# A change to a kernel

A Trainium2 kernel in Tile for eight cores. Each change is traced through the code before it is run; then its result is given, and at the end why.

## The inputs

From the reference program:

~~~python
kernel_name = 'mk_recurrent_d1_jaxref_r4_aa4fe6'
_drawn_inputs = setup_float32
def setup_float32(seed: int=0):
    np.random.seed(seed)
    _w = jnp.asarray
    def _L0_attn_setup():
        import jax, jax.numpy as jnp
        import numpy as np
        D_MODEL = 512
        N_HEADS = 16
        SEQ_LEN = 512
        BATCH = 2
        BIAS_MAX = 8.0
        def alibi_bias(n_heads, seq_len, dtype):
            pos = jnp.arange(1 - seq_len, 1, dtype=dtype)
            m = jnp.arange(1, n_heads + 1, dtype=dtype) * (BIAS_MAX / n_heads)
            slopes = 1.0 / 2.0 ** m
            return pos[None, :] * slopes[:, None]
        key = jax.random.key(0)
        k1, k2, k3 = jax.random.split(key, 3)
        s = 1.0 / np.sqrt(D_MODEL)
        x = jax.random.normal(k1, (BATCH, SEQ_LEN, D_MODEL), dtype=jnp.float32)
        Wqkv = jax.random.normal(k2, (3 * D_MODEL, D_MODEL), dtype=jnp.float32) * s
        b_qkv = jnp.zeros((3 * D_MODEL,), dtype=jnp.float32)
        Wout = jax.random.normal(k3, (D_MODEL, D_MODEL), dtype=jnp.float32) * s
        b_out = jnp.zeros((D_MODEL,), dtype=jnp.float32)
        return {'x': x, 'Wqkv': Wqkv, 'b_qkv': b_qkv, 'Wout': Wout, 'b_out': b_out}
    _L0_attn_in = _L0_attn_setup()
    def _L0_ffn_setup():
        import jax, jax.numpy as jnp
        import numpy as np
        DIM = 512
        HIDDEN = 2048
        NUM_EXPERTS = 2
        BATCH, SEQ = (4, 256)
        key = jax.random.key(0)
        k1, k2, k3, k4 = jax.random.split(key, 4)
        x = jax.random.normal(k1, (BATCH, SEQ, DIM), dtype=jnp.float32)
        w_router = jax.random.normal(k2, (NUM_EXPERTS, DIM), dtype=jnp.float32) * (1.0 / np.sqrt(DIM))
        w_fc = jax.random.normal(k3, (NUM_EXPERTS, HIDDEN, DIM), dtype=jnp.float32) * (1.0 / np.sqrt(DIM))
        w_proj = jax.random.normal(k4, (NUM_EXPERTS, DIM, HIDDEN), dtype=jnp.float32) * (1.0 / np.sqrt(HIDDEN))
        return {'x': x, 'w_router': w_router, 'w_fc': w_fc, 'w_proj': w_proj}
    _L0_ffn_in = _L0_ffn_setup()
    _d = {'L0_attn_x': _L0_attn_in['x'], 'L0_attn_Wqkv': _L0_attn_in['Wqkv'], 'L0_attn_b_qkv': _L0_attn_in['b_qkv'], 'L0_attn_Wout': _L0_attn_in['Wout'], 'L0_attn_b_out': _L0_attn_in['b_out'], 'L0_ffn_w_router': _L0_ffn_in['w_router'], 'L0_ffn_w_fc': _L0_ffn_in['w_fc'], 'L0_ffn_w_proj': _L0_ffn_in['w_proj']}
    _x0 = _d['L0_attn_x']
    _d['L0_attn_x'] = jax.random.normal(jax.random.fold_in(jax.random.key(0), 1), (8, 512, 512), dtype=_x0.dtype)
    del _x0
    return _d
def setup_float32(seed=0):
    import zlib
    import numpy as np
    out = dict(_drawn_inputs(seed))
    spreads = {'L0_attn_b_qkv': (0.0, 0.1), 'L0_attn_b_out': (0.0, 0.1)}
    factors = {}
    for name, (base, spread) in spreads.items():
        noise = np.random.default_rng([zlib.crc32(name.encode()), seed]).standard_normal(out[name].shape)
        drawn = base * np.exp(spread * noise) if base else spread * noise
        out[name] = jnp.asarray(drawn.astype(out[name].dtype))
    for name, factor in factors.items():
        out[name] = (out[name] * factor).astype(out[name].dtype)
    return out
def setup_inputs():
    return {k: jnp.asarray(v).astype(jnp.bfloat16) for k, v in setup_float32(0).items()}
~~~

## The kernel

This version passes the check below.

~~~python
import numpy as np
import concourse.bass as bass
from concourse import mybir
from concourse.kernels.custom_comms.operand import get_peer_info
from concourse.libnrt import PhysicalAddress
from concourse.replica_groups import logical_to_physical_core_id
BF = mybir.dt.bfloat16
F32 = mybir.dt.float32
F16 = mybir.dt.float16
I32 = mybir.dt.int32
ACT = mybir.ActivationFunctionType
ALU = mybir.AluOpType
AX = mybir.AxisListType
ET = mybir.EngineType
H = 16
NS = 640
def input_shard_spec():
    return {"L0_attn_x": (("core_a", "core_b", "hbm"), None, None)}
def _qwidth(h):
    return 128 if h < 2 else 256 if h < 4 else 512
def _exp_pieces():
    cols, table = {}, []
    for h in range(H):
        slope = 2.0 ** (-(h + 1) * 0.5)
        R = _qwidth(h)
        for kt in range(4):
            for a in range(0, 512, R):
                if a + R <= 128 * kt:
                    continue
                cols[h, kt, a] = len(table)
                k = 128 * kt + np.arange(128)
                table.append(slope * (k - (a + R / 2)))
    return cols, np.stack(table, 1).astype(np.float32)
TBLK = {0: [0, 4], 1: [0, 1, 3, 4], 2: [0, 1, 2, 3, 4], 3: [0, 1, 2, 3, 4]}
def kernel(tc, ins, outs):
    nc = tc.nc
    x, wqkv, bqkv = ins["L0_attn_x"], ins["L0_attn_Wqkv"], ins["L0_attn_b_qkv"]
    wout, bout = ins["L0_attn_Wout"], ins["L0_attn_b_out"]
    wr, wfc, wproj = ins["L0_ffn_w_router"], ins["L0_ffn_w_fc"], ins["L0_ffn_w_proj"]
    out = outs[0]
    V, S, G, PE = nc.vector, nc.scalar, nc.gpsimd, nc.tensor
    ecols, etab = _exp_pieces()
    NE = etab.shape[1]
    p = np.arange(128)
    tok = p[:, None] + 128 * np.arange(4)[None, :]
    blk = p[:, None] + 128 * np.arange(5)[None, :]
    thr = np.tile(np.array([[128.0, 256.0, 384.0]]), (128, 1))
    f32c = np.concatenate([etab, 639.0 - tok, blk, thr], 1).astype(np.float32)
    f16c = np.concatenate([np.eye(128), (p[:, None] < p[None, :])], 1).astype(np.float16)
    f32d = nc.inline_tensor(f32c, name="f32c")
    f16d = nc.inline_tensor(f16c, name="f16c")
    from contextlib import ExitStack
    with ExitStack() as st:
        cst = st.enter_context(tc.sbuf_pool(name="cst", bufs=1))
        wrk = st.enter_context(tc.sbuf_pool(name="wrk", bufs=2))
        psum = st.enter_context(tc.psum_pool(name="psum", bufs=1))
        def ps(tag, bufs, dtype=F32, shape=(128, 512)):
            return psum.tile(list(shape), dtype, name=tag, tag=tag, bufs=bufs)
        x_sb = cst.tile([128, 4, 512], BF, name="x_sb")
        for t in range(4):
            nc.sync.dma_start(out=x_sb[:, t, :], in_=x[0, t * 128 : (t + 1) * 128, :])
        fc = cst.tile([128, f32c.shape[1]], F32, name="fc")
        hc = cst.tile([128, f16c.shape[1]], F16, name="hc")
        bqk = cst.tile([8, 128], BF, name="bqk")
        wr2 = cst.tile([2, 512], BF, name="wr2")
        brow = cst.tile([1, 1024], BF, name="brow")
        S.dma_start(out=wr2[:], in_=wr[:, :])
        S.dma_start(out=hc[:], in_=f16d[:, :])
        S.dma_start(out=fc[:], in_=f32d[:, :])
        G.dma_start(out=bqk[:], in_=bqkv[0:1024].rearrange("(t p) -> t p", p=128))
        G.dma_start(out=brow[:, 0:512], in_=bqkv[1024:1536].unsqueeze(0))
        G.dma_start(out=brow[:, 512:1024], in_=bout[:].unsqueeze(0))
        ebias = fc[:, 0:NE]
        c639 = fc[:, NE : NE + 4]
        cblk = fc[:, NE + 4 : NE + 9]
        cthr = fc[:, NE + 9 : NE + 12]
        id16 = hc[:, 0:128]
        tri16 = hc[:, 128:256]
        epst = cst.tile([128, 1], F32, name="epst")
        V.memset(epst[:], 1e-5)
        warm = cst.tile([128, 512], BF, name="warm")
        V.memset(warm[:], 0.0)
        wact = cst.tile([128, 1], F32, name="wact")
        S.activation(out=wact[:], in_=epst[:], func=ACT.Sqrt)
        idb = cst.tile([128, 128], BF, name="idb")
        G.memset(idb[:], 1.0)
        G.affine_select(out=idb[:], in_=idb[:], pattern=[[1, 128]], compare_op=ALU.is_equal, fill=0.0, base=0, channel_multiplier=-1)
        pm = cst.tile([2, 128], BF, name="pm")
        G.memset(pm[:], 1.0)
        G.affine_select(out=pm[:], in_=pm[:], pattern=[[0, 128]], compare_op=ALU.is_ge, fill=-1.0, base=0, channel_multiplier=-1)
        ones16 = cst.tile([128, 128], F16, name="ones16")
        G.memset(ones16[:], 1.0)
        onesb = cst.tile([128, 128], BF, name="onesb")
        G.memset(onesb[:], 1.0)
        zrow = cst.tile([128, 512], BF, name="zrow")
        G.memset(zrow[:], 0.0)
        woT = cst.tile([128, 4, 512], BF, name="woT")
        wfT = cst.tile([128, 2 * 4 * 2048], BF, name="wfT")
        wpT = cst.tile([128, 2 * 16 * 512], BF, name="wpT")
        xs = cst.tile([128, 4, NS], BF, name="xs")
        qT = [cst.tile([128, 512], BF, name=f"qT{g}") for g in range(4)]
        kT = [cst.tile([128, 512], BF, name=f"kT{g}") for g in range(4)]
        v_sb = cst.tile([128, 4, 512], BF, name="v_sb")
        s_sb = cst.tile([128, 4, 512], BF, name="s_sb")
        ctxT = [cst.tile([128, 512], BF, name=f"ctxT{g}") for g in range(4)]
        ppT = [cst.tile([128, 512], BF, name=f"ppT{b}") for b in range(5)]
        hw = cst.tile([128, 4], F32, name="hw")
        early = late = cst
        dpool = st.enter_context(tc.tile_pool(name="dram", bufs=1, space=bass.MemoryType.DRAM))
        xs_d = dpool.tile([NS, 512], BF, name="xs_d")
        r0 = cst.tile([128, 4096], BF, name="r0", tag="r0")
        r1 = cst.tile([128, 4096], BF, name="r1", tag="r1")
        wqT = [v.rearrange("p (k n) -> p k n", k=4) for v in (r0[:, 0:2048], r0[:, 2048:4096], r1[:, 0:2048])]
        xnTa = r1[:, 2048:4096].rearrange("p (k n) -> p k n", k=4)
        for i in (2, 1, 0):
            nc.sync.dma_start_transpose(out=wqT[i], in_=wqkv[i * 512 : (i + 1) * 512, :])
        wf4 = wfT[:].rearrange("p (e k n) -> p e k n", e=2, k=4)
        wp4 = wpT[:].rearrange("p (e j n) -> p e j n", e=2, j=16)
        def load_fc(e):
            for q in range(4):
                r = slice(q * 512, q * 512 + 512)
                nc.sync.dma_start_transpose(out=wf4[:, e, :, r], in_=wfc[e, r, :])
        def load_proj(e):
            for q in range(4):
                r = slice(q * 512, q * 512 + 512)
                nc.sync.dma_start_transpose(out=wp4[:, e, q * 4 : q * 4 + 4, :], in_=wproj[e, :, r])
        load_fc(0)
        xn = early.tile([128, 4, 512], BF, name="xn")
        mv = early.tile([128, 4, 2], F32, name="mv")
        rstd = early.tile([128, 4], F32, name="rstd")
        for i in range(10):
            w = ps("av", 2)
            PE.matmul(w[:], lhsT=warm[:, 0:128], rhs=warm[:], start=True, stop=True)
        wdp = ps("av", 2)
        PE.matmul(wdp[:], lhsT=pm[:], rhs=wr2[:], start=True, stop=True)
        wd = early.tile([128, 512], F32, name="wd")
        S.copy(out=wd[:], in_=wdp[:])
        for t in range(4):
            st6 = wrk.tile([128, 6], F32, name="st6")
            V.bn_stats(out=st6[:], in_=x_sb[:, t, :])
            V.bn_aggr(out=mv[:, t, :], in_=st6[:])
            S.activation(out=rstd[:, t : t + 1], in_=mv[:, t, 1:2], func=ACT.Sqrt, bias=epst[:])
            V.reciprocal(out=rstd[:, t : t + 1], in_=rstd[:, t : t + 1])
            V.tensor_scalar(
                out=xn[:, t, :], in0=x_sb[:, t, :], scalar1=mv[:, t, 0:1], scalar2=rstd[:, t : t + 1],
                op0=ALU.subtract, op1=ALU.mult,
            )
            tp = ps("hp", 2, BF)
            for k in range(4):
                PE.transpose(tp[:, k * 128 : (k + 1) * 128], xn[:, t, k * 128 : (k + 1) * 128], idb[:])
            S.copy(out=xnTa[:, :, t * 128 : (t + 1) * 128], in_=tp[:].rearrange("p (k q) -> p k q", k=4))
        dl = early.tile([128, 4], F32, name="dl")
        for t in range(4):
            junk = wrk.tile([128, 512], F32, name="th")
            V.scalar_tensor_tensor(
                out=junk[:], in0=x_sb[:, t, :], scalar=mv[:, t, 0:1], in1=wd[:], op0=ALU.subtract, op1=ALU.mult,
                accum_out=dl[:, t : t + 1],
            )
        V.tensor_tensor(out=dl[:], in0=dl[:], in1=rstd[:], op=ALU.mult)
        e0 = early.tile([128, 4], F16, name="e0")
        V.tensor_scalar(out=e0[:], in0=dl[:], scalar1=0.0, scalar2=None, op0=ALU.is_ge)
        ne0 = early.tile([128, 4], F32, name="ne0")
        V.tensor_scalar(out=ne0[:], in0=dl[:], scalar1=0.0, scalar2=None, op0=ALU.is_lt)
        rp = ps("av", 2)
        for t in range(4):
            for tt in range(t + 1):
                PE.matmul(
                    rp[:, t : t + 1], lhsT=tri16 if tt == t else ones16[:], rhs=e0[:, tt : tt + 1], start=tt == 0, stop=tt == t
                )
        for tt in range(4):
            PE.matmul(rp[:, 4:5], lhsT=ones16[:], rhs=e0[:, tt : tt + 1], start=tt == 0, stop=tt == 3)
        sc = early.tile([128, 5], F32, name="sc")
        V.tensor_tensor(out=sc[:, 0:4], in0=ne0[:], in1=c639, op=ALU.mult)
        V.tensor_tensor(out=sc[:, 0:4], in0=sc[:, 0:4], in1=rp[:, 0:4], op=ALU.add)
        V.tensor_tensor(out=sc[:, 4:5], in0=cblk[:, 0:1], in1=rp[:, 4:5], op=ALU.add)
        sci = early.tile([128, 5], I32, name="sci")
        V.tensor_copy(out=sci[:], in_=sc[:])
        eo = early.tile([128, 3], F32, name="eo")
        V.tensor_scalar(out=eo[:], in0=cthr, scalar1=rp[:, 4:5], scalar2=8192.0, op0=ALU.is_ge, op1=ALU.mult)
        eoi = cst.tile([128, 3], I32, name="eoi")
        V.tensor_copy(out=eoi[:], in_=eo[:])
        sc16 = early.tile([128, 4], F16, name="sc16")
        V.tensor_copy(out=sc16[:], in_=sc[:, 0:4])
        scat = []
        for t in range(5):
            scat.append(G.indirect_dma_start(
                out=xs_d[:, :], out_offset=bass.IndirectOffsetOnAxis(ap=sci[:, t : t + 1], axis=0),
                in_=xn[:, t, :] if t < 4 else zrow[:], in_offset=None,
            ))
        for i in range(5):
            for j in range(i):
                tc.declare_no_dep(scat[i].ins, scat[j].ins, reason="every slot is written once")
        S.activation(out=wact[:], in_=rstd[:, 3:4], func=ACT.Exp)
        bps = ps("av", 2, BF)
        PE.transpose(bps[:, 0:8], bqk[:], idb[0:8, 0:8])
        bqkT = cst.tile([128, 8], F32, name="bqkT")
        V.tensor_copy(out=bqkT[:], in_=bps[:, 0:8])
        bvb = cst.tile([128, 512], BF, name="bvb")
        bob = cst.tile([128, 512], BF, name="bob")
        bb = ps("av", 2)
        PE.matmul(bb[:], lhsT=onesb[0:1, :], rhs=brow[:, 0:512], start=True, stop=True)
        S.copy(out=bvb[:], in_=bb[:])
        for t in range(4):
            a = ps("av", 2)
            for k in range(4):
                PE.matmul(a[:], lhsT=xnTa[:, k, t * 128 : (t + 1) * 128], rhs=wqT[2][:, k, :], start=k == 0, stop=k == 3)
            V.tensor_tensor(out=v_sb[:, t, :], in0=a[:], in1=bvb[:], op=ALU.add)
        def qk(g):
            for which, dst in ((0, qT), (1, kT)):
                a = ps("hp", 2)
                o = g * 128
                for k in range(4):
                    PE.matmul(a[:], lhsT=wqT[which][:, k, o : o + 128], rhs=xnTa[:, k, :], start=k == 0, stop=k == 3)
                bc = bqkT[:, which * 4 + g : which * 4 + g + 1]
                if which == 0:
                    S.activation(out=dst[g][:], in_=a[:], func=ACT.Identity, bias=bc)
                else:
                    V.tensor_scalar(out=dst[g][:], in0=a[:], scalar1=bc, scalar2=None, op0=ALU.add)
        scale = 32.0 ** -0.5
        pts = {}
        def scores(g, kt):
            q0 = 128 * kt
            pt = late.tile([128, 4, 512 - q0], BF, name=f"pt{kt}", bufs=2)
            sp = ps("s", 1, F32, (128, 4, 512))
            for i in range(4):
                r = slice(32 * i, 32 * i + 32)
                PE.matmul(sp[:, i, q0:512], lhsT=kT[g][r, q0 : q0 + 128], rhs=qT[g][r, q0:512], start=True, stop=True)
            for i in range(4):
                h = 4 * g + i
                R = _qwidth(h)
                for a in range(0, 512, R):
                    lo, hi = max(a, q0), a + R
                    if hi <= lo:
                        continue
                    c = ecols[h, kt, a]
                    S.activation(
                        out=pt[:, i, lo - q0 : hi - q0], in_=sp[:, i, lo:hi], func=ACT.Exp, bias=ebias[:, c : c + 1], scale=scale
                    )
            G.affine_select(
                out=pt[:, :, 0:128], in_=pt[:, :, 0:128], pattern=[[0, 4], [1, 128]], compare_op=ALU.is_ge, fill=0.0,
                base=0, channel_multiplier=-1,
            )
            pts[g, kt] = pt
        def av(g):
            cp = ps("av", 2)
            dp = ps("av", 2)
            for kt in range(4):
                for i in range(4):
                    r = slice(32 * i, 32 * i + 32)
                    PE.matmul(dp[r, 128 * kt : 512], lhsT=onesb[:, 0:32], rhs=pts[g, kt][:, i, :], start=kt == 0, stop=kt == 3, tile_position=(0, 32 * i))
            for kt in range(4):
                for i in range(4):
                    h = 4 * g + i
                    r = slice(32 * i, 32 * i + 32)
                    PE.matmul(cp[r, 128 * kt : 512], lhsT=v_sb[:, kt, h * 32 : h * 32 + 32], rhs=pts[g, kt][:, i, :], start=kt == 0, stop=kt == 3, tile_position=(0, 32 * i))
            rec = wrk.tile([128, 512], F32, name="rec")
            V.reciprocal(out=rec[:], in_=dp[:])
            V.tensor_tensor(out=ctxT[g][:], in0=cp[:], in1=rec[:], op=ALU.mult)
        lbuf = []
        def late_s():
            if len(lbuf) % 4 == 0:
                lbuf.append(ps("s", 1, F32, (128, 4, 512)))
            else:
                lbuf.append(lbuf[-1])
            return lbuf[-1][:, (len(lbuf) - 1) % 4, :]
        def outproj(t):
            a = late_s()
            for g in range(4):
                PE.matmul(a[:], lhsT=ctxT[g][:, t * 128 : (t + 1) * 128], rhs=woT[:, g, :], start=g == 0, stop=g == 3)
            V.tensor_tensor(out=s_sb[:, t, :], in0=a[:], in1=bob[:], op=ALU.add)
            V.tensor_scalar(out=s_sb[:, t, :], in0=s_sb[:, t, :], scalar1=hw[:, t : t + 1], scalar2=None, op0=ALU.mult)
        qk(0)
        scores(0, 0)
        qk(1)
        scores(0, 1)
        qk(2)
        scores(0, 2)
        qk(3)
        scores(0, 3)
        nc.sync.dma_start_transpose(out=xs[:, :, :], in_=xs_d[:, :])
        load_proj(0)
        load_fc(1)
        load_proj(1)
        nc.sync.dma_start_transpose(out=woT[:, :, :], in_=wout[:, :])
        scores(1, 0)
        scores(1, 1)
        scb = early.tile([128, 4, 128], F16, name="scb")
        G.tensor_copy(out=scb[:], in_=sc16[:].unsqueeze(2).to_broadcast([128, 4, 128]))
        def unpermuter():
            ab = early.tile([128, 4], F32, name="ab")
            V.tensor_scalar(out=ab[:], in0=dl[:], scalar1=-1.0, scalar2=None, op0=ALU.mult)
            V.tensor_tensor(out=ab[:], in0=ab[:], in1=dl[:], op=ALU.min)
            S.activation(out=ab[:], in_=ab[:], func=ACT.Exp)
            V.tensor_scalar(out=ab[:], in0=ab[:], scalar1=2.0, scalar2=2.0, op0=ALU.mult, op1=ALU.add)
            V.reciprocal(out=hw[:], in_=ab[:])
            bb = ps("av", 2)
            PE.matmul(bb[:], lhsT=onesb[0:1, :], rhs=brow[:, 512:1024], start=True, stop=True)
            S.copy(out=bob[:], in_=bb[:])
            srp = ps("av", 2)
            for t in range(4):
                PE.matmul(srp[:, t * 128 : (t + 1) * 128], lhsT=scb[:, t, :], rhs=id16, start=True, stop=True)
            srow = early.tile([128, 512], F16, name="srow")
            V.tensor_copy(out=srow[:], in_=srp[:])
            for b in range(5):
                V.tensor_scalar(out=ppT[b][:], in0=srow[:], scalar1=cblk[:, b : b + 1], scalar2=None, op0=ALU.is_equal)
        big = cst
        recv = []
        for i in range(4):
            rt = cst.tile([128, 4096 if i < 2 else 3584], BF, name=f"r{i}", tag=f"r{i}")[:, 0:3584]
            recv.append(rt.rearrange("p (r d) -> p r d", r=7) if i < 2 else rt.rearrange("p (r t d) -> p r t d", r=7, t=2))
        eoff = {0: 0, 4: 8192}
        for i, b in enumerate((1, 2, 3)):
            eoff[b] = nc.values_load(
                eoi[0:1, i : i + 1], engines=[ET.PE], min_val=0, max_val=8192,
                skip_runtime_bounds_check_because="a comparison result times 8192",
            )
        ysb, asb, yps = {}, {}, {}
        for b in range(5):
            ysb[b] = late.tile([128, 512], BF, name=f"y{b}")
        def fcg(b, jg, act=False):
            if jg == 0:
                asb[b] = late.tile([128, 16, 128], BF, name="a_sb", bufs=2)
            hp = ps("hp", 2)
            for jj in range(4):
                j = jg * 4 + jj
                for k in range(4):
                    PE.matmul(
                        hp[:, jj * 128 : (jj + 1) * 128], lhsT=wfT[:, bass.ds(eoff[b] + (k * 2048 + j * 128), 128)],
                        rhs=xs[:, k, b * 128 : (b + 1) * 128], start=k == 0, stop=k == 3,
                    )
            hv = hp[:].rearrange("p (j q) -> p j q", j=4)
            lr = wrk.tile([128, 4, 128], BF, name="lr")
            lm = wrk.tile([128, 4, 128], BF, name="lm")
            if act:
                S.activation(out=lr[:], in_=hv, func=ACT.Abs, scale=0.5)
            else:
                V.tensor_scalar(out=lr[:], in0=hv, scalar1=0.5, scalar2=None, op0=ALU.mult)
            V.tensor_tensor(out=lm[:], in0=hv, in1=lr[:], op=ALU.max)
            G.tensor_tensor(out=asb[b][:, jg * 4 : jg * 4 + 4, :], in0=lm[:], in1=lm[:], op=ALU.mult)
        def proj(b, j0, j1, c0=0, c1=512):
            if j0 == 0:
                yps[b, c0] = ps("av", 2)
            yp = yps[b, c0]
            for j in range(j0, j1):
                PE.matmul(yp[:, 0 : c1 - c0], lhsT=asb[b][:, j, :], rhs=wpT[:, bass.ds(eoff[b] + (j * 512 + c0), c1 - c0)], start=j == 0, stop=j == 15)
            if j1 == 16:
                V.tensor_copy(out=ysb[b][:, c0:c1], in_=yp[:, 0 : c1 - c0])
        ot = {}
        def gate(gp, t, c0, c1, o):
            n = c1 - c0
            th = wrk.tile([128, 512], F32, name="th")
            S.activation(out=th[:, 0:n], in_=gp[:, c0:c1], func=ACT.Tanh, scale=hw[:, t : t + 1])
            u = wrk.tile([128, 512], BF, name="u")
            V.scalar_tensor_tensor(out=u[:, 0:n], in0=th[:, 0:n], scalar=1.0, in1=gp[:, c0:c1], op0=ALU.add, op1=ALU.mult)
            V.tensor_tensor(out=u[:, 0:n], in0=u[:, 0:n], in1=s_sb[:, t, c0:c1], op=ALU.mult)
            V.tensor_tensor(out=o, in0=u[:, 0:n], in1=x_sb[:, t, c0:c1], op=ALU.add)
        def unperm(gp, t, blocks, first, last, c0=0, c1=512):
            for n, b in enumerate(blocks):
                PE.matmul(
                    gp[:, c0:c1], lhsT=ppT[b][:, t * 128 : (t + 1) * 128], rhs=ysb[b][:, c0:c1],
                    start=first and n == 0, stop=last and n == len(blocks) - 1,
                )
        def combine(t):
            gp = late_s()
            unperm(gp, t, TBLK[t], True, True)
            ot[t] = late.tile([128, 512], BF, name=f"o{t}")
            gate(gp, t, 0, 512, ot[t][:])
        fcg(0, 0)
        fcg(0, 1)
        scores(1, 2)
        fcg(0, 2)
        fcg(0, 3)
        scores(1, 3)
        av(0)
        unpermuter()
        proj(0, 0, 8)
        scores(2, 0)
        proj(0, 8, 16)
        fcg(4, 0)
        fcg(4, 1)
        scores(2, 1)
        fcg(4, 2)
        fcg(4, 3)
        scores(2, 2)
        av(1)
        scores(2, 3)
        proj(4, 0, 8)
        scores(3, 0)
        proj(4, 8, 16)
        fcg(1, 0)
        fcg(1, 1)
        scores(3, 1)
        fcg(1, 2)
        fcg(1, 3)
        scores(3, 2)
        av(2)
        scores(3, 3)
        proj(1, 0, 16)
        fcg(3, 0)
        fcg(3, 1)
        fcg(3, 2)
        fcg(3, 3)
        av(3)
        proj(3, 0, 16)
        pid = nc.sync.partition_id()
        with tc.collective(replica_groups=[list(range(8))], shared_outs=recv, sems=4) as cc:
            def send(i):
                for arm in tc.SwitchCoreId([ET.Pool], n=128):
                    rank = arm.logical % 8
                    base = arm.logical - rank
                    if rank == 0:
                        total = 0
                        for r in range(1, 8):
                            src = PhysicalAddress.from_phys(logical_to_physical_core_id(base + r, arm.node_id_4), node_id=arm.node_id_4)
                            total += bin(get_peer_info(src, arm.pa).peer_dma_mask).count("1")
                        cc.wait_entry_barrier(synchronizes=[recv[i]])
                        cc.wait_inc(cc.sems[i], total, acquire=[recv[i]])
                    else:
                        dst = PhysicalAddress.from_phys(logical_to_physical_core_id(base, arm.node_id_4), node_id=arm.node_id_4)
                        pi = get_peer_info(arm.pa, dst)
                        cc.remote_dma(
                            recv[i][:, rank - 1], ot[i][:], remote_sem=cc.sems[i], pid=pi.peer_pid,
                            routing_id=pi.peer_routing_id, dma_engine_mask=pi.peer_dma_mask,
                        )
            def store(i):
                with tc.If(pid == 0):
                    if i < 2:
                        ts = slice(i * 128, (i + 1) * 128)
                        nc.sync.dma_start(out=out[0, ts, :], in_=ot[i][:])
                        nc.sync.dma_start(out=out[1:8, ts, :].rearrange("r p d -> p r d"), in_=recv[i])
                    else:
                        cs = slice(256 * (i - 2), 256 * (i - 1))
                        nc.sync.dma_start(out=out[0, 256:512, cs].rearrange("(t p) d -> p t d", p=128), in_=ot[i][:])
                        for t in (2, 3):
                            nc.sync.dma_start(out=out[1:8, t * 128 : t * 128 + 128, cs].rearrange("r p d -> p r d"), in_=recv[i][:, :, t - 2, :])
            outproj(0)
            outproj(1)
            fcg(2, 0, True)
            combine(0)
            send(0)
            fcg(2, 1, True)
            outproj(2)
            outproj(3)
            combine(1)
            store(0)
            send(1)
            fcg(2, 2, True)
            fcg(2, 3, True)
            gp = {(t, c0): late_s() for c0 in (0, 256) for t in (2, 3)}
            for c0 in (0, 256):
                for t in (2, 3):
                    unperm(gp[t, c0], t, (0, 1, 3, 4), True, False, c0, c0 + 256)
            store(1)
            for i, c0, c1 in ((2, 0, 256), (3, 256, 512)):
                ot[i] = late.tile([128, 2, 256], BF, name=f"o{i}")
            proj(2, 0, 16, 0, 256)
            proj(2, 0, 16, 256, 512)
            for i, c0, c1 in ((2, 0, 256), (3, 256, 512)):
                for t in (2, 3):
                    unperm(gp[t, c0], t, (2,), False, True, c0, c1)
                    gate(gp[t, c0], t, c0, c1, ot[i][:, t - 2, :])
                send(i)
            store(2)
            store(3)
~~~

## The check

Each version is built for the chip and then run in the instruction-level simulator with its race detector on. The run must end, and the outputs must be finite and agree with the reference within bounds. A version can fail by a data race, a semaphore race, a deadlock, NaN or inf, wrong values, a read of memory that it has not written, or a refusal by the build. The simulator fills memory that was never written with NaN and refuses most reads of bytes that still belong to an earlier tile. Tile gives a tile its slot at its first write; tiles of one tag take their slots in the order in which the code first writes them, while other ready work may be reordered; a deadlock over slots is found when the kernel is built.

## Change 1, to the kernel above

~~~diff
--- before.py
+++ after.py
@@ -58,18 +58,32 @@
             return psum.tile(list(shape), dtype, name=tag, tag=tag, bufs=bufs)
         x_sb = cst.tile([128, 4, 512], BF, name="x_sb")
         for t in range(4):
-            nc.sync.dma_start(out=x_sb[:, t, :], in_=x[0, t * 128 : (t + 1) * 128, :])
+            (nc.sync if t % 2 == 0 else S).dma_start(out=x_sb[:, t, :], in_=x[0, t * 128 : (t + 1) * 128, :])
         fc = cst.tile([128, f32c.shape[1]], F32, name="fc")
         hc = cst.tile([128, f16c.shape[1]], F16, name="hc")
         bqk = cst.tile([8, 128], BF, name="bqk")
         wr2 = cst.tile([2, 512], BF, name="wr2")
         brow = cst.tile([1, 1024], BF, name="brow")
-        S.dma_start(out=wr2[:], in_=wr[:, :])
-        S.dma_start(out=hc[:], in_=f16d[:, :])
-        S.dma_start(out=fc[:], in_=f32d[:, :])
+        idb = cst.tile([128, 128], BF, name="idb")
+        pm = cst.tile([2, 128], BF, name="pm")
+        ones16 = cst.tile([128, 128], F16, name="ones16")
+        onesb = cst.tile([128, 128], BF, name="onesb")
+        zrow = cst.tile([128, 512], BF, name="zrow")
+        sched = tc.manual_schedule(engines={ET.PE, ET.Pool})
+        sched.__enter__()
+        G.dma_start(out=wr2[:], in_=wr[:, :])
         G.dma_start(out=bqk[:], in_=bqkv[0:1024].rearrange("(t p) -> t p", p=128))
+        G.memset(pm[:], 1.0)
+        G.affine_select(out=pm[:], in_=pm[:], pattern=[[0, 128]], compare_op=ALU.is_ge, fill=-1.0, base=0, channel_multiplier=-1)
+        G.memset(idb[:], 1.0)
+        G.affine_select(out=idb[:], in_=idb[:], pattern=[[1, 128]], compare_op=ALU.is_equal, fill=0.0, base=0, channel_multiplier=-1)
         G.dma_start(out=brow[:, 0:512], in_=bqkv[1024:1536].unsqueeze(0))
+        G.dma_start(out=hc[:], in_=f16d[:, :])
+        G.dma_start(out=fc[:], in_=f32d[:, :])
         G.dma_start(out=brow[:, 512:1024], in_=bout[:].unsqueeze(0))
+        G.memset(onesb[:], 1.0)
+        G.memset(ones16[:], 1.0)
+        G.memset(zrow[:], 0.0)
         ebias = fc[:, 0:NE]
         c639 = fc[:, NE : NE + 4]
         cblk = fc[:, NE + 4 : NE + 9]
@@ -82,18 +96,6 @@
         V.memset(warm[:], 0.0)
         wact = cst.tile([128, 1], F32, name="wact")
         S.activation(out=wact[:], in_=epst[:], func=ACT.Sqrt)
-        idb = cst.tile([128, 128], BF, name="idb")
-        G.memset(idb[:], 1.0)
-        G.affine_select(out=idb[:], in_=idb[:], pattern=[[1, 128]], compare_op=ALU.is_equal, fill=0.0, base=0, channel_multiplier=-1)
-        pm = cst.tile([2, 128], BF, name="pm")
-        G.memset(pm[:], 1.0)
-        G.affine_select(out=pm[:], in_=pm[:], pattern=[[0, 128]], compare_op=ALU.is_ge, fill=-1.0, base=0, channel_multiplier=-1)
-        ones16 = cst.tile([128, 128], F16, name="ones16")
-        G.memset(ones16[:], 1.0)
-        onesb = cst.tile([128, 128], BF, name="onesb")
-        G.memset(onesb[:], 1.0)
-        zrow = cst.tile([128, 512], BF, name="zrow")
-        G.memset(zrow[:], 0.0)
         woT = cst.tile([128, 4, 512], BF, name="woT")
         wfT = cst.tile([128, 2 * 4 * 2048], BF, name="wfT")
         wpT = cst.tile([128, 2 * 16 * 512], BF, name="wpT")
@@ -112,8 +114,8 @@
         r1 = cst.tile([128, 4096], BF, name="r1", tag="r1")
         wqT = [v.rearrange("p (k n) -> p k n", k=4) for v in (r0[:, 0:2048], r0[:, 2048:4096], r1[:, 0:2048])]
         xnTa = r1[:, 2048:4096].rearrange("p (k n) -> p k n", k=4)
-        for i in (2, 1, 0):
-            nc.sync.dma_start_transpose(out=wqT[i], in_=wqkv[i * 512 : (i + 1) * 512, :])
+        for i, a, b in ((0, 128, 256), (1, 128, 256), (2, 0, 512), (0, 256, 512), (1, 256, 512), (0, 0, 128), (1, 0, 128)):
+            nc.sync.dma_start_transpose(out=wqT[i][:, :, a:b], in_=wqkv[i * 512 + a : i * 512 + b, :])
         wf4 = wfT[:].rearrange("p (e k n) -> p e k n", e=2, k=4)
         wp4 = wpT[:].rearrange("p (e j n) -> p e j n", e=2, j=16)
         def load_fc(e):
@@ -128,27 +130,46 @@
         xn = early.tile([128, 4, 512], BF, name="xn")
         mv = early.tile([128, 4, 2], F32, name="mv")
         rstd = early.tile([128, 4], F32, name="rstd")
-        for i in range(10):
+        for i in range(9):
             w = ps("av", 2)
             PE.matmul(w[:], lhsT=warm[:, 0:128], rhs=warm[:], start=True, stop=True)
-        wdp = ps("av", 2)
-        PE.matmul(wdp[:], lhsT=pm[:], rhs=wr2[:], start=True, stop=True)
-        wd = early.tile([128, 512], F32, name="wd")
-        S.copy(out=wd[:], in_=wdp[:])
-        for t in range(4):
+        wdp = ps("s", 1, F32, (128, 4, 512))
+        PE.matmul(wdp[:, 0, :], lhsT=pm[:], rhs=wr2[:], start=True, stop=True)
+        wd = wdp[:, 0, :]
+        bvb = cst.tile([128, 512], BF, name="bvb")
+        bob = cst.tile([128, 512], BF, name="bob")
+        bqkT = cst.tile([128, 8], F32, name="bqkT")
+        def bn(t):
             st6 = wrk.tile([128, 6], F32, name="st6")
             V.bn_stats(out=st6[:], in_=x_sb[:, t, :])
             V.bn_aggr(out=mv[:, t, :], in_=st6[:])
             S.activation(out=rstd[:, t : t + 1], in_=mv[:, t, 1:2], func=ACT.Sqrt, bias=epst[:])
+        tps = {}
+        def norm(t):
             V.reciprocal(out=rstd[:, t : t + 1], in_=rstd[:, t : t + 1])
             V.tensor_scalar(
                 out=xn[:, t, :], in0=x_sb[:, t, :], scalar1=mv[:, t, 0:1], scalar2=rstd[:, t : t + 1],
                 op0=ALU.subtract, op1=ALU.mult,
             )
-            tp = ps("hp", 2, BF)
+            tps[t] = tp = ps("hp", 2, BF)
             for k in range(4):
                 PE.transpose(tp[:, k * 128 : (k + 1) * 128], xn[:, t, k * 128 : (k + 1) * 128], idb[:])
-            S.copy(out=xnTa[:, :, t * 128 : (t + 1) * 128], in_=tp[:].rearrange("p (k q) -> p k q", k=4))
+        def tcopy(t):
+            S.copy(out=xnTa[:, :, t * 128 : (t + 1) * 128], in_=tps[t][:].rearrange("p (k q) -> p k q", k=4))
+        with tc.manual_schedule(engines={ET.DVE, ET.Activation}):
+            bn(0)
+            bn(1)
+            norm(0)
+            bn(2)
+            tcopy(0)
+            norm(1)
+            bn(3)
+            tcopy(1)
+            norm(2)
+            tcopy(2)
+            norm(3)
+            tcopy(3)
+            S.activation(out=wact[:], in_=rstd[:, 3:4], func=ACT.Exp)
         dl = early.tile([128, 4], F32, name="dl")
         for t in range(4):
             junk = wrk.tile([128, 512], F32, name="th")
@@ -161,46 +182,43 @@
         V.tensor_scalar(out=e0[:], in0=dl[:], scalar1=0.0, scalar2=None, op0=ALU.is_ge)
         ne0 = early.tile([128, 4], F32, name="ne0")
         V.tensor_scalar(out=ne0[:], in0=dl[:], scalar1=0.0, scalar2=None, op0=ALU.is_lt)
-        rp = ps("av", 2)
-        for t in range(4):
-            for tt in range(t + 1):
-                PE.matmul(
-                    rp[:, t : t + 1], lhsT=tri16 if tt == t else ones16[:], rhs=e0[:, tt : tt + 1], start=tt == 0, stop=tt == t
-                )
-        for tt in range(4):
-            PE.matmul(rp[:, 4:5], lhsT=ones16[:], rhs=e0[:, tt : tt + 1], start=tt == 0, stop=tt == 3)
         sc = early.tile([128, 5], F32, name="sc")
-        V.tensor_tensor(out=sc[:, 0:4], in0=ne0[:], in1=c639, op=ALU.mult)
-        V.tensor_tensor(out=sc[:, 0:4], in0=sc[:, 0:4], in1=rp[:, 0:4], op=ALU.add)
-        V.tensor_tensor(out=sc[:, 4:5], in0=cblk[:, 0:1], in1=rp[:, 4:5], op=ALU.add)
         sci = early.tile([128, 5], I32, name="sci")
-        V.tensor_copy(out=sci[:], in_=sc[:])
-        eo = early.tile([128, 3], F32, name="eo")
-        V.tensor_scalar(out=eo[:], in0=cthr, scalar1=rp[:, 4:5], scalar2=8192.0, op0=ALU.is_ge, op1=ALU.mult)
         eoi = cst.tile([128, 3], I32, name="eoi")
-        V.tensor_copy(out=eoi[:], in_=eo[:])
         sc16 = early.tile([128, 4], F16, name="sc16")
-        V.tensor_copy(out=sc16[:], in_=sc[:, 0:4])
-        scat = []
-        for t in range(5):
-            scat.append(G.indirect_dma_start(
-                out=xs_d[:, :], out_offset=bass.IndirectOffsetOnAxis(ap=sci[:, t : t + 1], axis=0),
-                in_=xn[:, t, :] if t < 4 else zrow[:], in_offset=None,
-            ))
-        for i in range(5):
-            for j in range(i):
-                tc.declare_no_dep(scat[i].ins, scat[j].ins, reason="every slot is written once")
-        S.activation(out=wact[:], in_=rstd[:, 3:4], func=ACT.Exp)
+        def slots():
+            rp = ps("av", 2)
+            for t in range(4):
+                for tt in range(t + 1):
+                    PE.matmul(
+                        rp[:, t : t + 1], lhsT=tri16 if tt == t else ones16[:], rhs=e0[:, tt : tt + 1], start=tt == 0, stop=tt == t
+                    )
+            for tt in range(4):
+                PE.matmul(rp[:, 4:5], lhsT=ones16[:], rhs=e0[:, tt : tt + 1], start=tt == 0, stop=tt == 3)
+            V.tensor_tensor(out=sc[:, 0:4], in0=ne0[:], in1=c639, op=ALU.mult)
+            V.tensor_tensor(out=sc[:, 0:4], in0=sc[:, 0:4], in1=rp[:, 0:4], op=ALU.add)
+            V.tensor_tensor(out=sc[:, 4:5], in0=cblk[:, 0:1], in1=rp[:, 4:5], op=ALU.add)
+            V.tensor_copy(out=sci[:], in_=sc[:])
+            eo = early.tile([128, 3], F32, name="eo")
+            V.tensor_scalar(out=eo[:], in0=cthr, scalar1=rp[:, 4:5], scalar2=8192.0, op0=ALU.is_ge, op1=ALU.mult)
+            V.tensor_copy(out=eoi[:], in_=eo[:])
+            V.tensor_copy(out=sc16[:], in_=sc[:, 0:4])
+            scat = []
+            for t in range(5):
+                scat.append(G.indirect_dma_start(
+                    out=xs_d[:, :], out_offset=bass.IndirectOffsetOnAxis(ap=sci[:, t : t + 1], axis=0),
+                    in_=xn[:, t, :] if t < 4 else zrow[:], in_offset=None,
+                ))
+            for i in range(5):
+                for j in range(i):
+                    tc.declare_no_dep(scat[i].ins, scat[j].ins, reason="every slot is written once")
         bps = ps("av", 2, BF)
         PE.transpose(bps[:, 0:8], bqk[:], idb[0:8, 0:8])
-        bqkT = cst.tile([128, 8], F32, name="bqkT")
         V.tensor_copy(out=bqkT[:], in_=bps[:, 0:8])
-        bvb = cst.tile([128, 512], BF, name="bvb")
-        bob = cst.tile([128, 512], BF, name="bob")
         bb = ps("av", 2)
         PE.matmul(bb[:], lhsT=onesb[0:1, :], rhs=brow[:, 0:512], start=True, stop=True)
         S.copy(out=bvb[:], in_=bb[:])
-        for t in range(4):
+        def val(t):
             a = ps("av", 2)
             for k in range(4):
                 PE.matmul(a[:], lhsT=xnTa[:, k, t * 128 : (t + 1) * 128], rhs=wqT[2][:, k, :], start=k == 0, stop=k == 3)
@@ -212,13 +230,19 @@
                 for k in range(4):
                     PE.matmul(a[:], lhsT=wqT[which][:, k, o : o + 128], rhs=xnTa[:, k, :], start=k == 0, stop=k == 3)
                 bc = bqkT[:, which * 4 + g : which * 4 + g + 1]
-                if which == 0:
-                    S.activation(out=dst[g][:], in_=a[:], func=ACT.Identity, bias=bc)
-                else:
-                    V.tensor_scalar(out=dst[g][:], in0=a[:], scalar1=bc, scalar2=None, op0=ALU.add)
+                V.tensor_scalar(out=dst[g][:], in0=a[:], scalar1=bc, scalar2=None, op0=ALU.add)
         scale = 32.0 ** -0.5
         pts = {}
+        pending = []
+        def flush():
+            while pending:
+                pt = pending.pop()
+                G.affine_select(
+                    out=pt[:, :, 0:128], in_=pt[:, :, 0:128], pattern=[[0, 4], [1, 128]], compare_op=ALU.is_ge, fill=0.0,
+                    base=0, channel_multiplier=-1,
+                )
         def scores(g, kt):
+            flush()
             q0 = 128 * kt
             pt = late.tile([128, 4, 512 - q0], BF, name=f"pt{kt}", bufs=2)
             sp = ps("s", 1, F32, (128, 4, 512))
@@ -236,12 +260,10 @@
                     S.activation(
                         out=pt[:, i, lo - q0 : hi - q0], in_=sp[:, i, lo:hi], func=ACT.Exp, bias=ebias[:, c : c + 1], scale=scale
                     )
-            G.affine_select(
-                out=pt[:, :, 0:128], in_=pt[:, :, 0:128], pattern=[[0, 4], [1, 128]], compare_op=ALU.is_ge, fill=0.0,
-                base=0, channel_multiplier=-1,
-            )
+            pending.append(pt)
             pts[g, kt] = pt
         def av(g):
+            flush()
             cp = ps("av", 2)
             dp = ps("av", 2)
             for kt in range(4):
@@ -258,32 +280,36 @@
             V.tensor_tensor(out=ctxT[g][:], in0=cp[:], in1=rec[:], op=ALU.mult)
         lbuf = []
         def late_s():
-            if len(lbuf) % 4 == 0:
-                lbuf.append(ps("s", 1, F32, (128, 4, 512)))
-            else:
-                lbuf.append(lbuf[-1])
-            return lbuf[-1][:, (len(lbuf) - 1) % 4, :]
+            if not lbuf:
+                lbuf.extend([ps("s", 1, F32, (128, 4, 512)), 0])
+            lbuf[1] += 1
+            return lbuf[0][:, (lbuf[1] - 1) % 4, :]
         def outproj(t):
             a = late_s()
             for g in range(4):
                 PE.matmul(a[:], lhsT=ctxT[g][:, t * 128 : (t + 1) * 128], rhs=woT[:, g, :], start=g == 0, stop=g == 3)
             V.tensor_tensor(out=s_sb[:, t, :], in0=a[:], in1=bob[:], op=ALU.add)
             V.tensor_scalar(out=s_sb[:, t, :], in0=s_sb[:, t, :], scalar1=hw[:, t : t + 1], scalar2=None, op0=ALU.mult)
+        qk(1)
+        val(0)
+        slots()
+        scores(1, 0)
+        val(1)
+        val(2)
+        scores(1, 1)
+        qk(2)
+        scores(1, 2)
+        val(3)
+        scores(1, 3)
+        qk(3)
+        scores(2, 0)
         qk(0)
-        scores(0, 0)
-        qk(1)
-        scores(0, 1)
-        qk(2)
-        scores(0, 2)
-        qk(3)
-        scores(0, 3)
+        scores(2, 1)
         nc.sync.dma_start_transpose(out=xs[:, :, :], in_=xs_d[:, :])
         load_proj(0)
         load_fc(1)
         load_proj(1)
         nc.sync.dma_start_transpose(out=woT[:, :, :], in_=wout[:, :])
-        scores(1, 0)
-        scores(1, 1)
         scb = early.tile([128, 4, 128], F16, name="scb")
         G.tensor_copy(out=scb[:], in_=sc16[:].unsqueeze(2).to_broadcast([128, 4, 128]))
         def unpermuter():
@@ -366,42 +392,39 @@
             ot[t] = late.tile([128, 512], BF, name=f"o{t}")
             gate(gp, t, 0, 512, ot[t][:])
         fcg(0, 0)
+        av(1)
         fcg(0, 1)
-        scores(1, 2)
+        scores(2, 2)
         fcg(0, 2)
+        scores(2, 3)
         fcg(0, 3)
-        scores(1, 3)
-        av(0)
         unpermuter()
+        scores(3, 0)
         proj(0, 0, 8)
-        scores(2, 0)
+        av(2)
+        scores(3, 1)
         proj(0, 8, 16)
+        scores(3, 2)
         fcg(4, 0)
+        scores(3, 3)
         fcg(4, 1)
-        scores(2, 1)
         fcg(4, 2)
+        scores(0, 0)
         fcg(4, 3)
-        scores(2, 2)
-        av(1)
-        scores(2, 3)
+        av(3)
+        fcg(1, 0)
+        scores(0, 1)
         proj(4, 0, 8)
-        scores(3, 0)
+        scores(0, 2)
         proj(4, 8, 16)
-        fcg(1, 0)
         fcg(1, 1)
-        scores(3, 1)
+        scores(0, 3)
         fcg(1, 2)
         fcg(1, 3)
-        scores(3, 2)
-        av(2)
-        scores(3, 3)
+        av(0)
         proj(1, 0, 16)
         fcg(3, 0)
         fcg(3, 1)
-        fcg(3, 2)
-        fcg(3, 3)
-        av(3)
-        proj(3, 0, 16)
         pid = nc.sync.partition_id()
         with tc.collective(replica_groups=[list(range(8))], shared_outs=recv, sems=4) as cc:
             def send(i):
@@ -433,19 +456,22 @@
                         nc.sync.dma_start(out=out[0, 256:512, cs].rearrange("(t p) d -> p t d", p=128), in_=ot[i][:])
                         for t in (2, 3):
                             nc.sync.dma_start(out=out[1:8, t * 128 : t * 128 + 128, cs].rearrange("r p d -> p r d"), in_=recv[i][:, :, t - 2, :])
+            fcg(3, 2)
+            fcg(3, 3)
             outproj(0)
             outproj(1)
+            proj(3, 0, 16)
+            combine(0)
             fcg(2, 0, True)
-            combine(0)
             send(0)
             fcg(2, 1, True)
             outproj(2)
             outproj(3)
             combine(1)
             store(0)
-            send(1)
             fcg(2, 2, True)
             fcg(2, 3, True)
+            send(1)
             gp = {(t, c0): late_s() for c0 in (0, 256) for t in (2, 3)}
             for c0 in (0, 256):
                 for t in (2, 3):
@@ -453,12 +479,17 @@
             store(1)
             for i, c0, c1 in ((2, 0, 256), (3, 256, 512)):
                 ot[i] = late.tile([128, 2, 256], BF, name=f"o{i}")
-            proj(2, 0, 16, 0, 256)
-            proj(2, 0, 16, 256, 512)
-            for i, c0, c1 in ((2, 0, 256), (3, 256, 512)):
+            def last(i, c0, c1):
                 for t in (2, 3):
                     unperm(gp[t, c0], t, (2,), False, True, c0, c1)
                     gate(gp[t, c0], t, c0, c1, ot[i][:, t - 2, :])
-                send(i)
+            proj(2, 0, 16, 0, 256)
+            proj(2, 0, 8, 256, 512)
+            last(2, 0, 256)
+            send(2)
+            proj(2, 8, 16, 256, 512)
+            last(3, 256, 512)
+            send(3)
             store(2)
             store(3)
+        sched.__exit__(None, None, None)
~~~

### Trace

1. Hunks in order.
 - `x_sb` loads alternate between the SP and Activation queues.
 - `wr2`, `hc` and `fc` loads move to the Pool queue. `idb`, `pm`, `ones16`, `onesb` and `zrow` are declared and filled earlier. `sched` opens a manual order for PE and Pool.
 - The `wqkv` transposes are cut into seven column ranges of `r0` and `r1`.
 - Nine warm matmuls replace ten. `wdp` moves from tag "av" to tag "s" and `wd` becomes a PSUM view. `bn`, `norm` and `tcopy` run under a nested manual order for DVE and Activation.
 - Slot computation becomes `slots()`, value projection becomes `val(t)`, and both q and k biases go to Vector.
 - The causal mask is deferred through `pending` and `flush()`.
 - `late_s` uses one "s" tile for ever, rotating over four banks.
 - Head groups run 1, 2, 3, 0. The calls of `av`, `fcg`, `proj` and `scores` are interleaved anew.
 - The tail moves `fcg(3,2)`, `fcg(3,3)` and `proj(3)` into the collective, moves `send(1)`, and splits `proj(2)` around `last`.

2. Early loads. `x_sb[:, t, :]` has four disjoint writers, t=0 and 2 on SP, t=1 and 3 on Activation, each plain. `S.dma_start` there is HWDGE, and the Trainium skill (DMA: Bandwidth & Descriptors) restricts concurrent transposing streams, not a plain DMA beside a transpose. All transposes here stay on `nc.sync`. `hc`, `fc`, `wr2` on Pool are plain copies without a cast. Each constant is written before its first reader in code: `pm` and `wr2` before `wdp`, `idb` before the transposes, `onesb` and `brow` before `bb`, `zrow` before the scatter. Nothing open.

3. Transposes. For i=0 and 1 the ranges are 128–256, 256–512 and 0–128, which cover 0–512 once. i=2 is whole. `wqT[0][:, :, 128:256]` is a [128, 4, 128] view with row step 512, fed by 128 rows of 512 columns. The strided destination form already appears in `wf4[:, e, :, r]`. Byte offsets are 0, 256 and 512, multiples of 32, and row counts are multiples of 16, as the skill's transpose constraints ask. `qk(1)` reads only 128:256; the other ranges are written earlier in code than `qk(2)`, `qk(3)` and `qk(0)`. Correct.

4. `wd` in PSUM. `V.scalar_tensor_tensor(... in0=x_sb[:, t, :], ..., in1=wd[:], ...)` has one tensor input in PSUM, `wdp[:, 0, :]`, and a scalar from SBUF `mv`. The Trainium skill (PSUM) allows at most one PSUM tensor input, so the operand is legal. Only bank 0 of the four is written and only bank 0 is read. Tag "s" has one slot. `scores(1, 0)` needs it back, which takes the four `dl` reads. Those depend on `x_sb`, `mv` and `wdp` only, no later PE work. No cycle.

5. Normalisation under manual order. DVE: bn0, bn1, norm0, bn2, norm1, bn3, norm2, norm3. Activation: sqrt0, sqrt1, sqrt2, copy0, sqrt3, copy1, copy2, copy3, Exp. Does any op precede its input? `norm(0)` needs sqrt0, `tcopy(0)` needs norm0's transposes, and `norm(2)`'s "hp" tile needs copy0 to free one of two slots; copy0 stands earlier. `st6` with two slots is reused at bn2 after bn0's `bn_aggr`. The final Exp reads `rstd[:, 3:4]` after `norm(3)`. Every edge points backwards in the text.

6. First PE phase. "av" sequence after the warm tiles: `bps`, `bb`, val0, `rp`, val1, val2, val3, each drained by Vector or Scalar with no later PE work. `rp` waits for `e0`, from `dl`. `slots()` writes `sci`, `sc16`, `eoi`, and issues the scatter before `nc.sync.dma_start_transpose(out=xs...)`, `scb` and `values_load` in code, so these names are written before their reads. `bvb` is copied before `val(0)`. All four `val` calls precede `av(1)`.

7. Deferred mask. `scores` calls `flush()` before creating its own tile, so `pending` holds at most one. Trips: scores(1,1) masks (1,0); scores(2,0) masks (1,3), ahead of `av(1)`; scores(3,0) masks (2,3), ahead of `av(2)`; scores(0,0) masks (3,3), ahead of `av(3)`; `av(0)` itself flushes (0,3). No probability tile is read unmasked. `pt{kt}` has two slots: (3,0) needs (1,0), whose last reader `av(1)` precedes; (0,0) needs (2,0), whose last reader `av(2)` precedes. Pool gets each `affine_select` after its exps. Closed.

8. "av" slots around split projections. The code now reads `proj(0, 0, 8)`, `av(2)`, `scores(3, 1)`, `proj(0, 8, 16)`. `yp` of block 0 holds one of two slots until its copy after j=15. `av(2)` needs two tiles. Is that a deadlock with PE held in program order? The tile calls take no slot; first writes do. `dp` is written first and takes the second slot. `cp`'s first matmul then needs a slot, and `yp` cannot give one, as its second half is later on PE. `dp`'s last accessor is `V.reciprocal(out=rec[:], in_=dp[:])`, which needs only `dp`'s matmuls and a `rec` slot (two buffers, the previous one freed by an earlier multiply). DVE is outside the manual order here, so the reciprocal can be placed before `cp`'s matmuls. `dp` is then released and `cp` takes its slot. The suspicion closes on the order of the two matmul loops: denominators first.

9. Other split places. `proj(4,0,8)` to `proj(4,8,16)` encloses only `scores(0,2)`. `av(3)` stands after block 0 is copied and before block 4 starts; `av(0)` stands after block 4. `proj(2,0,16,0,256)` and `proj(2,0,8,256,512)` take two slots, with nothing else wanting "av". `unpermuter` uses `bb` and `srp` with no projection open.

10. `a_sb` with two slots, in order 0, 4, 1, 3, 2. `fcg(1,0)` precedes `proj(4,...)` but needs block 0's slot, freed by `proj(0,8,16)`. `fcg(3,0)` needs block 4's, freed by `proj(4,8,16)`. `fcg(2,0)` needs block 1's, freed by `proj(1,0,16)`. All precede.

11. `late_s`. Calls: outproj0→bank 0, outproj1→1, combine0→2, outproj2→3, outproj3→0, combine1→1, gp(2,0)→2, gp(3,0)→3, gp(2,256)→0, gp(3,256)→1. Does bank reuse within one tile lose data? outproj3 overwrites bank 0 after outproj0's Vector read, a tracked write after read on one tile. The four `gp` groups have separate banks, so no `start` clears another's bits. A final `unperm` with `start=False` continues its own bank. The gates of combine0 and combine1 read before `gp` writes their banks. Nothing else takes tag "s" after scores(0,3).

12. Tail data. `combine(0)` uses blocks 0 and 4; `combine(1)` uses 0, 1, 3, 4, and `proj(3, 0, 16)` precedes both. `outproj` needs `ctxT[0]`, written by `av(0)`, and `hw` and `bob`, written by `unpermuter`. `last(2, 0, 256)` reads `ysb[2][:, 0:256]`, copied after the first projection; `last(3, 256, 512)` follows `proj(2, 8, 16, 256, 512)`. `hw` and `x_sb` persist.

13. Pool with the collective. Pool order is fcg(2,0) square, send0, squares of fcg(2,1), (2,2), (2,3), send1, send2, send3. On rank 0 each `cc.wait_inc` blocks Pool until seven peers send. A peer's send0 needs its own `ot[0]`, which depends on no later Pool work. All cores meet the sends in order 0, 1, 2, 3, each on its own semaphore `cc.sems[i]`. The square of fcg(2,1) waits behind send0, but gate(0) does not depend on it. `recv[0]` and `recv[1]` reuse `r0` and `r1` after `qk(0)` and `val(3)`, both far earlier. No cycle across cores.

14. Weighing. How the builder treats nested manual orders and blocks inside them is not printed. Riskiest is `cp` wanting an "av" slot while block 0's `yp` is open; it closes on `V.reciprocal(out=rec[:], in_=dp[:])` freeing `dp` on an engine free to run ahead. Next is the single rotating `late_s` tile, closed by the bank table of step 11. No fault was found, so the forecast is a pass.

Verdict before the run: it passes the check (chance of passing: 83 in 100).

### Result

The version passed the check.

## Why change 1 passed

A near version deadlocked:

~~~text
concourse.bass_interp.DeadlockException: Deadlock detected!
Tile s_1649 (needed by I-1658, InstMatmult from kernel.py::386) is waiting for a slot of tag 's' (without tag= or offset=, a tile's tag is its name) of pool 'psum' (bufs=1); all of that tag's slots are held by s_1439.
If the tiles on a line above must be live at the same time, raise bufs= for their tag or give some of them another tag.
Core 0, ins I-1659, InstMatmult from kernel.py::386 deadlocked waiting for instruction I-1658, InstMatmult from kernel.py::386 to start in instruction I-1659
[cut]
~~~

From that version to this one:

~~~diff
--- before.py
+++ after.py
@@ -281,9 +281,8 @@
         lbuf = []
         def late_s():
-            if len(lbuf) % 4 == 0:
-                lbuf.append(ps("s", 1, F32, (128, 4, 512)))
-            else:
-                lbuf.append(lbuf[-1])
-            return lbuf[-1][:, (len(lbuf) - 1) % 4, :]
+            if not lbuf:
+                lbuf.extend([ps("s", 1, F32, (128, 4, 512)), 0])
+            lbuf[1] += 1
+            return lbuf[0][:, (lbuf[1] - 1) % 4, :]
         def outproj(t):
             a = late_s()
~~~

The place most easily broken is the tail's use of tag "s", which has one slot. `gp` takes four places through `late_s()`. Their first matmuls are issued for `c0` 0 and then 256, and the groups for `c0` 0 close only in `last(2, 0, 256)`, later on PE.

The near version took a new tile on every fourth call. Ten calls split 4, 4, 2: `gp` for `c0` 0 fell in the second tile and `gp` for `c0` 256 in the third. The third tile's first matmul then waits for the second tile's release, which needs matmuls that PE, held in code order by `manual_schedule(engines={ET.PE, ET.Pool})`, reaches only afterwards. The message says this: `s_1649` waits for tag 's' with bufs=1, held by `s_1439`. By the hunk headers, line 386 of the near version is the `PE.matmul(` in `unperm`. The third tile is the only tile of tag "s" whose first write is there, so these are the third and second tiles.

`if not lbuf:` takes a single tile, so no later call asks for a slot. Banks run 0, 1, 2, 3, 0, 1, 2, 3, 0, 1. Each reuse follows a Vector or gate read of the same bank, and the four open groups sit in banks 2, 3, 0, 1.

In the kernel before the change the 4-4-2 split also stood. PE had no manual order there, so likely the scheduler could issue the `c0` 256 matmuls after the second tile was released. The rule of slots comes from the message and the check's text.

On a chip. No chip run of this version is shown, and a pass in the simulator leaves that open.

The trace in hindsight. Step 11 decided it: its bank table is right, and "Nothing else takes tag "s" after scores(0,3)" closes the slot. It tested the tile for lost data, not for the slot cycle that the near version met. Step 14 ranked `cp` and the open `yp` as riskier; that doubt, closed in step 8, is settled by the pass.

Step 13 is false: "each `cc.wait_inc` blocks Pool until seven peers send". By default it only declares a coming count and holds no engine; later accesses of `recv[i]` wait. The conclusion of no cycle stands without it.

Step 14's remark on nested manual orders rested on builder behaviour not printed; the pass settles that this nesting builds.

To carry over. When a change pins PE to code order, check for each one-slot PSUM tag whether a new tile's first matmul precedes, in that order, the last matmul of the tile still holding the slot.
